# A change to a kernel

A Trainium2 kernel in Tile. Each change is traced through the code before it is run; then its result is given, and at the end why.

## The inputs

From the reference program:

~~~python
kernel_name = 'mk_gnn_preln_d4_gnn_r16_3c1c4b'
~~~

The reference program's inputs, by name, type and shape:

~~~text
x: float32 [3125, 128]
src: int32 [100000]
dst: int32 [100000]
edge_type_16: int32 [100000]
edge_weight: float32 [100000]
L0_gnn_W1: float32 [128, 128]
L0_gnn_a_src1: float32 [4, 32]
L0_gnn_a_dst1: float32 [4, 32]
L0_gnn_b1: float32 [128]
L0_gnn_W2: float32 [128, 128]
L0_gnn_a_src2: float32 [4, 32]
L0_gnn_a_dst2: float32 [4, 32]
L0_gnn_b2: float32 [128]
L1_gnn_weights: float32 [4, 128, 128]
L2_gnn_Wself1: float32 [128, 128]
L2_gnn_Wneigh1: float32 [128, 128]
L2_gnn_b1: float32 [128]
L2_gnn_Wself2: float32 [128, 128]
L2_gnn_Wneigh2: float32 [128, 128]
L2_gnn_b2: float32 [128]
L2_gnn_Wself3: float32 [128, 128]
L2_gnn_Wneigh3: float32 [128, 128]
L2_gnn_b3: float32 [128]
L2_gnn_Wskip1: float32 [128, 128]
L2_gnn_Wskip2: float32 [128, 128]
L2_gnn_g1: float32 [128]
L2_gnn_beta1: float32 [128]
L2_gnn_g2: float32 [128]
L2_gnn_beta2: float32 [128]
L2_gnn_g3: float32 [128]
L2_gnn_beta3: float32 [128]
L2_gnn_a1: float32 []
L2_gnn_a2: float32 []
L2_gnn_a3: float32 []
L3_gnn_edge_emb_W: float32 [16, 32]
L3_gnn_msg_W: float32 [128, 160]
L3_gnn_msg_b: float32 [128]
L3_gnn_upd_W: float32 [128, 128]
L3_gnn_upd_b: float32 [128]
L3_gnn_ln_g: float32 [128]
L3_gnn_ln_b: float32 [128]
~~~

## The kernel

This version passes the check below. Parts that the changes do not touch are left out, as marked.

~~~python
from contextlib import ExitStack
import concourse.bass as bass
import concourse.tile as tile
from concourse import mybir
from concourse._compat import with_exitstack
F32 = mybir.dt.float32
BF16 = mybir.dt.bfloat16
I32 = mybir.dt.int32
U8 = mybir.dt.uint8
FP8 = mybir.dt.float8e4
AF = mybir.ActivationFunctionType
OP = mybir.AluOpType
AX = mybir.AxisListType
PSUM = bass.MemoryType.PSUM
DRAM = bass.MemoryType.DRAM
P = 128
N = 3125
NB = 25
NP = NB * P
TAIL = N - (NB - 1) * P
D = 128
E = 100000
ROWS = -(-E // P)
EP = ROWS * P
NT = 16
ET = 32
HEADS = 4
HC = D // HEADS
KL = 4
NBK = NB * NB
SLOTS = -(-(ROWS + NBK - 1) // 8) * 8
SLOTS3 = -(-(ROWS + NB - 1) // 8) * 8
CH = [(c * 512, min(512, NP - c * 512)) for c in range(-(-NP // 512))]
MOST = 16.0
SPREAD = 60.0
GB = 5
GN = NB // GB
GW = GB * P
F1 = HC + 1
F2 = 2 * F1
CAP = [8, 4, 3, 3] + 15 * [2] + 6 * [1]
N_SLOTS = [NB * c + NB * c % 2 for c in CAP]
BASE = [sum(N_SLOTS[:d]) * P for d in range(NB + 1)]
TABLE = BASE[NB] + 9 * NB * P
EC = 896
# ... lines 46 to 51 stand in the diff
CB = [(q, min(4, NB - q)) for q in range(0, NB, 4)]
def bc(ap, shape):
    return ap.to_broadcast(shape)
def row_bcast(ap, width):
    return bass.AP(tensor=ap.tensor, offset=ap.offset, ap=[[0, P], [1, width]])
class Gnn:
    def __init__(self, ctx, tc, a, out):
        self.tc, self.nc, self.a, self.out = tc, tc.nc, a, out
        self.const = ctx.enter_context(tc.tile_pool(name="const", bufs=1))
        self.fence = {}
        self.dram = ctx.enter_context(tc.tile_pool(name="dram", bufs=1, space=DRAM))
    def constants(self):
        nc, k = self.nc, self.const
        jp = k.tile([P, P], I32, name="jp")
        nc.gpsimd.iota(jp, pattern=[[1, P]], base=0, channel_multiplier=-1)
        self.ident = k.tile([P, P], F32, name="ident")
        nc.vector.tensor_scalar(self.ident, jp, 0.0, None, op0=OP.is_equal)
        self.ident16 = k.tile([P, P], BF16, name="ident16")
        nc.vector.tensor_copy(self.ident16, self.ident)
        self.after = k.tile([P, P], F32, name="after")
        nc.vector.tensor_scalar(self.after, jp, 0.0, None, op0=OP.is_gt)
        self.ones = k.tile([P, P], F32, name="ones")
        nc.vector.memset(self.ones, 1.0)
        self.lane = k.tile([P, P], F32, name="lane")
        nc.gpsimd.iota(self.lane, pattern=[[1, P]], base=0, channel_multiplier=0,
                       allow_small_or_imprecise_dtypes=True)
        self.part = k.tile([P, 1], F32, name="part")
        nc.gpsimd.iota(self.part, pattern=[[1, 1]], base=0, channel_multiplier=1,
                       allow_small_or_imprecise_dtypes=True)
        self.real = k.tile([P, 1], F32, name="real")
        nc.vector.tensor_scalar(self.real, self.part, float(TAIL), None, op0=OP.is_lt)
# ... lines 83 to 90 left out
    def to_block(self, pool, out, value):
        nc = self.nc
        whole = pool.tile(list(value.shape), I32, name="whole")
        nc.vector.tensor_copy(whole, value)
        nc.vector.tensor_scalar(whole, whole, 7, None, op0=OP.arith_shift_right)
        nc.vector.tensor_copy(out, whole)
    def scatter_sorted(self, work, psum, rec, key, nb, dst):
# ... lines 98 to 103 left out
        pre = psum.tile([P, 2, nb], F32, name="pre")
        nc.tensor.matmul(pre[:, 0, :], lhsT=self.after, rhs=tot, start=True, stop=True)
        nc.tensor.matmul(pre[:, 1, :], lhsT=self.ones, rhs=tot, start=True, stop=True)
        both = work.tile([P, 2, nb], F32, name="both")
        nc.vector.tensor_copy(both, pre)
        upto = work.tile([P, nb], F32, name="upto")
# ... lines 110 to 125 left out
    def wait_for(self, ins, other):
        self.tc.add_manual_dep(ins, other.name,
                               mybir.DependencyInfo(mybir.DependencyClass.Sync, mybir.DependencyReason.DATA),
                               reason="rows are in place")
    def read(self, dma, table):
        self.wait_for(dma.ins, self.fence[table.tensor.name])
    def scatter(self, dst, parts, **bounds):
# ... lines 133 to 135 left out
        for idx, rows in parts:
# ... lines 137 to 142 left out
        fence = nc.sync.dma_start(seen, dst[0:1, 0:4])
        for ins in done:
            self.wait_for(fence.ins, ins)
        self.fence[key] = fence.ins
    def sort_edges(self):
        nc, tc, a = self.nc, self.tc, self.a
        self.sorted = self.dram.tile([EP, 4], F32, name="sorted")
        halfway = self.dram.tile([EP, 4], F32, name="halfway")
        counts = self.dram.tile([NB, NB], F32, name="counts")
        with ExitStack() as s:
            work = s.enter_context(tc.tile_pool(name="sort", bufs=1))
            hot = s.enter_context(tc.tile_pool(name="hot", bufs=2))
# ... lines 155 to 188 left out
            self.count = self.slot_pool.tile([P, NBK], F32, name="count")
# ... lines 190 to 195 left out
    def slots(self, pool, work, psum, count, nb, n_slots, extra):
# ... lines 197 to 203 left out
        end = cumsum(count, "end")
# ... lines 205 to 214 left out
        s0 = work.tile([P, nb], F32, name="s0")
# ... lines 216 to 220 left out
        nc.gpsimd.iota(number, pattern=[[1, nb]], base=0, channel_multiplier=0,
                       allow_small_or_imprecise_dtypes=True)
        slot = work.tile([P, groups], F32, name="slot")
        nc.gpsimd.iota(slot, pattern=[[P, groups]], base=0, channel_multiplier=1,
                       allow_small_or_imprecise_dtypes=True)
        names = ["row", "first", "final"] + list(extra)
        got = {m: work.tile([P, groups], F32, name="of_" + m) for m in names}
# ... lines 228 to 237 left out
        row = work.tile([P, groups], I32, name="row")
        nc.vector.tensor_add(got["row"], got["row"], slot)
        nc.vector.tensor_scalar(got["row"], got["row"], float(ROWS - 1), None, op0=OP.min)
        nc.vector.tensor_copy(row, got["row"])
# ... lines 242 to 246 left out
    def spread(self, psum, out, col):
        ps = psum.tile([P, P], F32, name="spread_ps")
        self.nc.tensor.transpose(ps, bc(col, [P, P]), self.ident)
        self.nc.scalar.copy(out, ps)
    def flip(self, psum, out, block):
        ps = psum.tile([P, P], F32, name="spread_ps")
        self.nc.tensor.transpose(ps, block, self.ident)
        self.nc.scalar.copy(out, ps)
    def slot_records(self, hot, row, g):
        r = hot.tile([P, P * 4], F32, name="records")
        self.read(self.nc.gpsimd.indirect_dma_start(
            out=r, out_offset=None, in_=self.sorted.rearrange("(r e) f -> r (e f)", e=P),
            in_offset=bass.IndirectOffsetOnAxis(ap=row[:, g : g + 1], axis=0)), self.sorted)
# ... lines 260 to 271 stand in the diff
            psum = s.enter_context(tc.tile_pool(name="plan_ps", bufs=4, space=PSUM))
            db = work.tile([P, NB, NB], F32, name="db")
            nc.gpsimd.iota(db, pattern=[[P, NB], [0, NB]], base=0, channel_multiplier=0,
                           allow_small_or_imprecise_dtypes=True)
            sb = work.tile([P, NB, NB], F32, name="sb")
            nc.gpsimd.iota(sb, pattern=[[0, NB], [P, NB]], base=0, channel_multiplier=0,
                           allow_small_or_imprecise_dtypes=True)
            to = work.tile([P, NB, NB], F32, name="to")
            nc.gpsimd.iota(to, pattern=[[1, NB], [P * NB, NB]], base=0, channel_multiplier=0,
                           allow_small_or_imprecise_dtypes=True)
            flat = lambda t: t.rearrange("p a b -> p (a b)")
            row, goes_on, ends, got, _ = self.slots(
                k, work, psum, self.count, NBK, SLOTS, {"d": flat(db), "s": flat(sb), "to": flat(to)})
            nc.vector.tensor_scalar(ends, ends, -float(1 << 17), float(1 << 17), op0=OP.mult, op1=OP.add)
            nc.vector.tensor_add(got["to"], got["to"], ends)
            place = work.tile([P, 1], F32, name="place")
            nc.vector.tensor_scalar(place, self.part, float(NB), None, op0=OP.mult)
            for g in range(g1):
                at, cols = slice(g, g + 1), slice(g * P, (g + 1) * P)
                r = self.slot_records(hot, row, g)
                for f, base, table in ((0, "s", self.src_of), (1, "d", self.dst_of), (3, None, self.w_of)):
                    t = hot.tile([P, P], F32, name=f"field{f}")
                    if base:
                        nc.vector.tensor_scalar(t, r[:, :, f], got[base][:, at], None, op0=OP.subtract)
                    else:
                        nc.vector.tensor_copy(t, r[:, :, f])
                    self.flip(psum, table[:, cols], t)
                self.spread(psum, self.on_of[:, cols], goes_on[:, at])
# ... lines 300 to 321 stand in the diff
            row, goes_on, _, got, s_end = self.slots(c, work, psum, count3, NB, SLOTS3, {"d": db})
            final = work.tile([P, NB], F32, name="final3")
            nc.vector.tensor_scalar(final, s_end, -1.0, float(P), op0=OP.add, op1=OP.mult)
            nc.vector.tensor_scalar(self.last3, final, self.part, None, op0=OP.add)
            for g in range(g3):
                at, cols = slice(g, g + 1), slice(g * P, (g + 1) * P)
                r = self.slot_records(hot, row, g)
                t = hot.tile([P, P], F32, name="field_d")
                nc.vector.tensor_scalar(t, r[:, :, 1], got["d"][:, at], None, op0=OP.subtract)
                self.flip(psum, self.dst3_of[:, cols], t)
                u = hot.tile([P, P], F32, name="field_r")
                nc.vector.scalar_tensor_tensor(u, r[:, :, 0], float(NT), r[:, :, 2], op0=OP.mult, op1=OP.add)
                v = hot.tile([P, P], F32, name="from_row")
                self.flip(psum, v, u)
                nc.vector.tensor_copy(self.from3_of[:, cols], v)
                self.spread(psum, self.on3_of[:, cols], goes_on[:, at])
    def build_graph(self):
# ... lines 339 to 341 left out
        with ExitStack() as s:
            hot = s.enter_context(tc.tile_pool(name="build", bufs=3))
# ... lines 344 to 347 left out
            def parts(prev):
# ... lines 349 to 361 left out
                            ps = psum.tile([P, 2, 2 * P], F32, name="ps")
# ... lines 363 to 369 left out
    def load_graph(self, dst, b, weights=False):
        g = self.graph
        one, row = 2 * P, NB * 2 * P
        at, step = (b * one + P, P * row) if weights else (b * P * row, one)
        self.read(self.nc.sync.dma_start(dst, bass.AP(
            tensor=g.tensor, offset=g.offset + at, ap=[[row, P], [step, NB], [1, P]])), g)
    def load(self, pool, name, shape, view=None):
        t = pool.tile(shape, F32, name="w_" + name)
        v = self.a[name]
        self.nc.sync.dma_start(t, v if view is None else view(v))
        return t
    def load_row(self, pool, name, width=D):
        return self.load(pool, name, [P, width], lambda v: row_bcast(v, width))
    def normalise(self, pool, y, x, eps=1e-5):
        nc = self.nc
        mean = pool.tile([P, NB], F32, name="mean")
        nc.vector.tensor_reduce(mean, x, axis=AX.X, op=OP.add)
        nc.vector.tensor_scalar(mean, mean, 1.0 / D, None, op0=OP.mult)
        nc.vector.tensor_tensor(y, x, bc(mean[:, :, None], [P, NB, D]), op=OP.subtract)
        square = pool.tile([P, NB, D], F32, name="square")
        nc.scalar.activation(square, y, AF.Square)
        rstd = pool.tile([P, NB], F32, name="rstd")
        nc.vector.tensor_reduce(rstd, square, axis=AX.X, op=OP.add)
# ... lines 393 to 397 left out
        for row, op in ((gain, OP.mult), (shift, OP.add)):
            self.nc.vector.tensor_tensor(y, y, bc(row[:, None, :], [P, NB, D]), op=op)
    def normal_relu(self, pool, y):
        with self.tc.tile_pool(name="norm", bufs=1) as tmp:
            self.normalise(tmp, y, self.x)
            self.nc.vector.tensor_scalar(y, y, 0.0, None, op0=OP.max)
    def copy(self, i, out, in_):
        if i % 2:
            self.nc.vector.tensor_copy(out, in_)
        else:
            self.nc.scalar.copy(out, in_)
    def to_features(self, psum, out, y):
        for i, (q, n) in enumerate(CB):
            ps = psum.tile([P, 4, P], F32, name="ps4")
# ... lines 412 to 414 left out
    def to_nodes(self, psum, y, x, use=None):
        for i, (q, n) in enumerate(CB):
            ps = psum.tile([P, 4, P], F32, name="ps4")
# ... lines 418 to 425 left out
            ps = psum.tile([P, 4, P], F32, name="ps4")
# ... lines 427 to 433 left out
            ps = psum.tile([P, 4, P], F32, name="ps4")
# ... lines 435 to 437 left out
    def gather_sum(self, stream, psum, y, weights=False):
        nc = self.nc
        ps = psum.tile([P, len(CH), 512], F32, name="ps_sum")
# ... lines 441 to 448 left out
    def survey_graph(self):
# ... lines 450 to 452 left out
        self.inv_col = self.const.tile([P, NB], F32, name="inv_col")
        with ExitStack() as s:
            one = s.enter_context(tc.tile_pool(name="survey", bufs=1))
            stream = s.enter_context(tc.tile_pool(name="survey_g", bufs=3))
# ... lines 457 to 636 left out
    def layer2(self):
        nc, tc = self.nc, self.tc
        with ExitStack() as s:
# ... lines 640 to 649 left out
            def sage(out, yT, i):
# ... lines 651 to 659 left out
                with tc.tile_pool(name="l2_norm", bufs=1) as tmp:
# ... lines 661 to 684 left out
    def layer3(self):
# ... lines 686 to 689 left out
        with ExitStack() as s:
            one = s.enter_context(tc.tile_pool(name="l3", bufs=1))
            h = one.tile([P, NB, D], F32, name="l3_h")
            hT = one.tile([P, NP], F32, name="l3_hT")
            updT = one.tile([D, D], F32, name="updT")
            upd_b, gain, shift = (self.load_row(one, f"L3_gnn_{m}") for m in ("upd_b", "ln_g", "ln_b"))
            with ExitStack() as s2:
                tmp = s2.enter_context(tc.tile_pool(name="l3_w", bufs=1))
                rows = s2.enter_context(tc.tile_pool(name="l3_rows", bufs=3))
                psum = s2.enter_context(tc.tile_pool(name="l3_ps", bufs=4, space=PSUM))
# ... lines 700 to 705 left out
                msgT = tmp.tile([D, D], F32, name="msgT")
                typeT = tmp.tile([ET, D], F32, name="typeT")
                embT = tmp.tile([ET, NT, P], F32, name="embT")
                for out, w, n, m in ((msgT, msg[:, :D], D, D), (updT, upd, D, D), (typeT, msg[:, D:], ET, D),
                                     (embT, emb, ET, NT)):
                    ps = psum.tile([P, 4, P], F32, name="ps4")
# ... lines 712 to 716 left out
                    ps = psum.tile([P, 4, P], F32, name="ps4")
# ... lines 718 to 727 left out
            with ExitStack() as s2:
                hot = s2.enter_context(tc.tile_pool(name="l3_hot", bufs=3))
                acc_pool = s2.enter_context(tc.tile_pool(name="l3_acc", bufs=3))
                psum = s2.enter_context(tc.tile_pool(name="l3_ps2", bufs=6, space=PSUM))
                prev = acc_pool.tile([P, D], F32, name="acc3_0", bufs=1)
                nc.vector.memset(prev, 0.0)
                for k0 in range(0, SLOTS3, per):
                    oh = hot.tile([P, per, P], F32, name="oh3")
# ... lines 736 to 739 left out
                    for j in range(per):
                        k = k0 + j
                        nc.gpsimd.indirect_dma_start(
                            out=m[:, j, :], out_offset=None, in_=table.rearrange("b p t f -> (b p t) f"),
                            in_offset=bass.IndirectOffsetOnAxis(ap=self.from3_of[:, k : k + 1], axis=0))
# ... lines 745 to 751 left out
            with ExitStack() as s2:
                tmp = s2.enter_context(tc.tile_pool(name="l3_end", bufs=1))
                psum = s2.enter_context(tc.tile_pool(name="l3_ps3", bufs=4, space=PSUM))
                agg = tmp.tile([P, NB, D], F32, name="agg")
                for b in range(NB):
                    nc.gpsimd.indirect_dma_start(
                        out=agg[:, b, :], out_offset=None, in_=sums.rearrange("k p f -> (k p) f"),
                        in_offset=bass.IndirectOffsetOnAxis(ap=self.last3[:, b : b + 1], axis=0))
                nc.vector.tensor_tensor(agg, agg, bc(self.inv_col[:, :, None], [P, NB, D]), op=OP.mult)
                aggT = tmp.tile([P, NP], F32, name="l3_aggT")
# ... lines 762 to 772 left out
                nc.sync.dma_start(o[(NB - 1) * P :, :], self.x[:TAIL, NB - 1, :])
class FastGnn(Gnn):
    def constants(self):
        super().constants()
        self.bad = self.const.tile([P, 3 * HEADS], F32, name="bad")
        self.nc.vector.memset(self.bad, 0.0)
    def split3(self, out, of, rest, engine=None):
        nc = self.nc
        engine = engine or nc.gpsimd
        hi, mid, lo = out
        nc.scalar.copy(hi, of)
# ... lines 784 to 796 stand in the diff
            work = s.enter_context(tc.tile_pool(name="place", bufs=1))
            hot = s.enter_context(tc.tile_pool(name="place_hot", bufs=3))
            psum = s.enter_context(tc.tile_pool(name="place_ps", bufs=1, space=PSUM))
            psum2 = s.enter_context(tc.tile_pool(name="place_ps2", bufs=2, space=PSUM))
            tile = lambda name, dt=F32: work.tile([A, EC], dt, name=name)
            rec = placed.tile([P, EK, A, FIELDS], BF16, name="rec")
            whole = E // EC
            rest = E - whole * EC
            raw = {}
            loads = (("dst", I32, NP, 0, nc.sync), ("src", I32, 0, 0, nc.scalar), ("edge_weight", F32, 0.0, 0, nc.sync),
                     ("edge_type_16", I32, 0, 0, nc.scalar), ("dst_next", I32, NP, 1, nc.sync))
# ... lines 808 to 829 left out
            db, sb, pair, unit = tile("db"), tile("sb"), tile("pair"), tile("unit")
# ... lines 831 to 844 left out
            row = psum.tile([P, P], F32, name="ps_small")
            nc.tensor.transpose(row[:, :A], bc(db[:, :1], [A, P]), self.ident[:A, :A])
            before = work.tile([A, A], F32, name="before")
# ... lines 848 to 853 left out
            cap, base, step = tile("cap"), tile("base"), tile("step")
# ... lines 855 to 866 left out
            left, wrong = tile("left"), work.tile([A, 2], F32, name="wrong")
            d0, d1 = tile("d0"), tile("d1")
# ... lines 869 to 889 left out
            lane, level = tile("lane_f"), tile("level_f")
# ... lines 891 to 902 left out
            for q, n in ((0, 4), (4, EK - 4)):
                ps = psum2.tile([P, 4, A], F32, name="ps_idx")
                for j in range(n):
                    nc.tensor.transpose(ps[:, j, :], lane[:, (q + j) * P : (q + j + 1) * P], self.ident[:A, :A])
                V.tensor_copy(idx[:, q : q + n], ps[:, :n])
            w = raw["edge_weight"]
            parts = [tile(f"w16_{i}", BF16) for i in range(3)]
            self.split3(parts, w, tile("rest"), V)
            of_i = tile("of_i", I32)
            fields = [(WT + i, p) for i, p in enumerate(parts)]
            for f, name in ((SL, "src"), (DL, "dst")):
                t = tile(f"field{f}", BF16)
# ... lines 915 to 923 stand in the diff
                    nc.tensor.transpose(ps[:, j, :], t[:, j * P : (j + 1) * P], self.ident16[:A, :A])
                nc.scalar.copy(rec[:, :, :, f], ps)
            key = self.table.tensor.name
            self.placed = []
            for c in range(ROWS):
                p, k = divmod(c, EK)
                st = nc.gpsimd.indirect_dma_start(
                    out=self.table, out_offset=bass.IndirectOffsetOnAxis(ap=idx[:, k, p : p + 1], axis=0),
                    in_=rec[:, k, p, :], in_offset=None)
                tc.declare_no_dep(st.ins, group=key, reason="each row has a place of its own")
                tc.add_to_no_dep_group(key, st.ins)
                self.placed.append(st.ins)
            sums = work.tile([A, NB], F32, name="sums")
            for d in range(NB):
                V.tensor_scalar(left, db, d + 0.5, None, op0=OP.is_lt, op1=OP.add, accum_out=sums[:, d : d + 1])
            ps = psum.tile([P, P], F32, name="ps_small")
# ... lines 940 to 964 stand in the diff
            hot = s.enter_context(tc.tile_pool(name="build_hot", bufs=2))
            out = s.enter_context(tc.tile_pool(name="build_out", bufs=2))
            psum = s.enter_context(tc.tile_pool(name="build_ps", bufs=3, space=PSUM))
            ps_keys = s.enter_context(tc.tile_pool(name="build_keys", bufs=2, space=PSUM))
            lane = one.tile([P, P, 2], BF16, name="lane16")
            nc.vector.tensor_copy(lane, bc(self.lane[:, :, None], [P, P, 2]))
            minus = one.tile([P, 1], F32, name="minus_most")
            nc.vector.memset(minus, -MOST)
            above = one.tile([P, NB * len(CB)], F32, name="above")
            for db in range(NB):
                cap = CAP[db]
                n_slots = N_SLOTS[db]
                halves = -(-n_slots // P)
                rows = n_slots // halves
                r = slots.tile([P, 2, P, FIELDS], BF16, name="slots")
                ld = nc.sync.dma_start(r[:rows, :halves], self.table[BASE[db] : BASE[db + 1]].rearrange(
                    "(a s e) f -> s a e f", a=halves, e=P))
                need = self.placed[: ENDS[db]]
                for ins in need:
                    self.wait_for(ld.ins, ins)
                tc.declare_no_dep(ld.ins, group=self.table.tensor.name, keep=need, reason="its edges are in these")
                w_out = out.tile([P, NB, P], F32, name="w_out")
                keys = ps_keys.tile([P, WT + 3, N_SLOTS[0]], BF16, name="keys")
                for a in range(halves):
# ... lines 989 to 994 stand in the diff
                    wide = [P, h, P, 2]
                    key = lambda f: bc(keys[:, f, x0 : x0 + 2 * h].rearrange("p (a b) -> p a b", b=2)[:, :, None, :], wide)
                    oh_s, oh_d = (hot.tile([P, BATCH // 2, P, 2], BF16, name=m) for m in ("oh_s", "oh_d"))
                    oh_w = hot.tile([P, 3, BATCH // 2, P, 2], BF16, name="oh_w")
                    for oh, f in ((oh_s, SL), (oh_d, DL)):
                        nc.vector.tensor_tensor(oh[:, :h], bc(lane[:, None], wide), key(f), op=OP.is_equal)
                    for t in range(3):
                        nc.vector.tensor_tensor(oh_w[:, t, :h], oh_s[:, :h], key(WT + t), op=OP.mult)
                    for x in range(k):
                        sb, c = divmod(x0 + x, cap)
# ... lines 1005 to 1010 left out
                        of = (slice(None), x // 2, slice(None), x % 2)
# ... lines 1012 to 1024 left out
    def load_graph(self, dst, b, weights=False):
        self.nc.sync.dma_start(dst.rearrange("p b s -> p (b s)"), self.weights[b])
    def attention(self, y, suffix):
        nc, tc = self.nc, self.tc
        with ExitStack() as s:
# ... lines 1030 to 1032 left out
            parts = one.tile([P, NB, HEADS, 3, F2], BF16, name="parts")
            bias = self.load_row(one, f"L0_gnn_b{suffix}")
            with ExitStack() as s2:
                tmp = s2.enter_context(tc.tile_pool(name="gat_h", bufs=1))
# ... lines 1037 to 1091 left out
            with ExitStack() as s2:
                tmp = s2.enter_context(tc.tile_pool(name="gat_r", bufs=1))
# ... lines 1094 to 1102 left out
                    rest = tmp.tile([P, GB, HEADS, F2], F32, name="rest")
                    self.split3([parts[:, at, :, i] for i in range(3)], r, rest)
            with ExitStack() as s2:
                stream = s2.enter_context(tc.tile_pool(name="gat_c", bufs=8))
# ... lines 1107 to 1127 left out
                        row = rows.tile([P, GW], F32, name="row")
# ... lines 1129 to 1163 left out
        with tc.tile_pool(name="l0", bufs=1) as one:
# ... lines 1165 to 1171 left out
    def layer1(self):
        nc, tc = self.nc, self.tc
        with ExitStack() as s:
# ... lines 1175 to 1191 left out
            with tc.tile_pool(name="l1_ps", bufs=4, space=PSUM) as psum, tc.tile_pool(name="l1_first", bufs=1) as tmp:
# ... lines 1193 to 1196 left out
            stream = s.enter_context(tc.tile_pool(name="l1_g", bufs=3))
# ... lines 1198 to 1221 left out
    def layer2(self):
        nc, tc = self.nc, self.tc
        last = 3 * D
        with ExitStack() as s:
# ... lines 1226 to 1244 left out
            def prepare(g, i):
# ... lines 1246 to 1248 left out
                    ps = psum.tile([P, 4, P], F32, name="ps_t")
# ... lines 1250 to 1268 left out
                rest = tmp.tile([P, GB, D], F32, name="rest")
                self.split3([parts[:, at, k * D : (k + 1) * D] for k in range(3)], z, rest)
            def finish(g, i):
                at = slice(g * GB, (g + 1) * GB)
                t = own[:, at]
                wide = lambda row: bc(row[:, None, :], [P, GB, D])
                each = lambda v: bc(v[:, :, None], [P, GB, D])
                mean = tmp.tile([P, GB], F32, name="mean")
                nc.vector.tensor_reduce(mean, t, axis=AX.X, op=OP.add)
                nc.vector.tensor_scalar(mean, mean, 1.0 / D, None, op0=OP.mult)
                nc.vector.tensor_tensor(t, t, each(mean), op=OP.subtract)
                square = tmp.tile([P, GB, D], F32, name="square")
                nc.scalar.activation(square, t, AF.Square)
                rstd = tmp.tile([P, GB], F32, name="rstd")
                nc.vector.tensor_reduce(rstd, square, axis=AX.X, op=OP.add)
                nc.vector.tensor_scalar(rstd, rstd, 1.0 / D, 1e-5, op0=OP.mult, op1=OP.add)
                nc.scalar.activation(rstd, rstd, AF.Sqrt)
                nc.vector.reciprocal(rstd, rstd)
                nc.vector.tensor_tensor(t, t, each(rstd), op=OP.mult)
                nc.vector.tensor_tensor(t, t, wide(rows["g", i]), op=OP.mult)
                nc.vector.tensor_tensor(t, t, wide(rows["beta", i]), op=OP.add)
                below = tmp.tile([P, GB, D], F32, name="square")
                nc.vector.tensor_scalar(below, t, 0.0, rows["a", i], op0=OP.min, op1=OP.mult)
                nc.vector.scalar_tensor_tensor(t, t, 0.0, below, op0=OP.max, op1=OP.add)
                if i < 2:
                    nc.vector.tensor_add(y[:, at], t, skip[i][:, at])
                    if i == 0:
                        nc.gpsimd.tensor_tensor(skip[1][:, at], skip[1][:, at], t, op=OP.add)
                else:
                    nc.vector.tensor_add(self.x[:, at], self.x[:, at], t)
            self.normal_relu(one, y)
            tmp = s.enter_context(tc.tile_pool(name="l2_tmp", bufs=2))
            for g in range(GN):
                prepare(g, 0)
            for i in range(3):
                n = last + (i == 0)
                ready = []
                for g in range(GN):
                    for db in range(g * GB, (g + 1) * GB):
                        ps = ps_sum.tile([P, 512], F32, name="ps_agg")
                        for sb in range(NB):
                            nc.tensor.matmul(ps[:, :n], lhsT=self.counts[:, sb, db * P : (db + 1) * P], rhs=parts[:, sb, :n],
                                             start=(sb == 0), stop=(sb == NB - 1))
                        inv = self.inv_col[:, db : db + 1]
                        if i == 0:
                            nc.vector.tensor_scalar(inv, ps[:, last : last + 1], 1.0, None, op0=OP.max)
                            nc.vector.reciprocal(inv, inv)
                        t = tmp.tile([P, D], F32, name="agg_t")
                        nc.vector.tensor_reduce(t, ps[:, :last].rearrange("p (s f) -> p f s", s=3), axis=AX.X, op=OP.add)
                        nc.vector.scalar_tensor_tensor(own[:, db, :], t, inv, own[:, db, :], op0=OP.mult, op1=OP.add)
                    finish(g, i)
                if i < 2:
# ... lines 1321 to 1326 stand in the diff
        nc.vector.tensor_reduce(got, self.bad, axis=AX.X, op=OP.add)
        whole = pool.tile([1, 1], I32, name="whole")
        with tc.tile_pool(name="general_ps", bufs=1, space=PSUM) as psum:
            ps = psum.tile([P, 1], F32, name="ps_got")
            nc.tensor.matmul(ps, lhsT=self.ones, rhs=got, start=True, stop=True)
            one = pool.tile([1, 1], F32, name="one")
            nc.vector.tensor_scalar(one, ps[:1], 0.5, None, op0=OP.is_gt)
            nc.vector.tensor_copy(whole, one)
        return nc.values_load(whole, min_val=0, max_val=1)
@with_exitstack
def kernel_body(ctx, tc, a, out):
    flag = ctx.enter_context(tc.tile_pool(name="flag", bufs=1))
    with ExitStack() as s:
        g = FastGnn(s, tc, a, out)
        g.constants()
        with ExitStack() as keep:
            with tc.tile_pool(name="placed", bufs=1) as placed:
# ... lines 1344 to 1350 stand in the diff
        g.layer3()
        general = g.is_general(flag)
    with tc.If(general > 0):
        with ExitStack() as s:
            g = Gnn(s, tc, a, out)
            g.constants()
            with tc.tile_pool(name="slots", bufs=1) as g.slot_pool:
                g.sort_edges()
# ... lines 1359 to 1395 left out
~~~

## The check

Each version is built for the chip and then run in the instruction-level simulator with its race detector on. The run must end, and the outputs must be finite and agree with the reference within bounds. A version can fail by a data race, a semaphore race, a deadlock, NaN or inf, wrong values, a read of memory that it has not written, or a refusal by the build. The simulator fills memory that was never written with NaN and refuses most reads of bytes that still belong to an earlier tile. Tile gives a tile its slot at its first write; tiles of one tag take their slots in the order in which the code first writes them, while other ready work may be reordered; a deadlock over slots is found when the kernel is built.

## Change 1, to the kernel above

~~~diff
--- before.py
+++ after.py
@@ -46,6 +46,8 @@
 EPART = -(-E // EC)
 EK = EC // P
 ENDS = [min(ROWS, int((E * min(1.0, (d + 1) * P / N) ** 0.5 + 720) / P) + 1) for d in range(NB)]
+LOW = [0] + [max(0, int((E * (d * P / N) ** 0.5 - 720) / P)) for d in range(1, NB)]
+WIDE = 4
 FIELDS = 8
 BATCH = 16
 SL, DL, WT, TYPE = 0, 1, 2, 5
@@ -260,12 +262,17 @@
         return r.rearrange("p (e f) -> p e f", f=4)
     def plan_slots(self):
         nc, tc, k = self.nc, self.tc, self.slot_pool
-        g1 = -(-SLOTS // P)
+        g1, g3 = -(-SLOTS // P), -(-SLOTS3 // P)
         self.src_of = k.tile([P, g1 * P], F32, name="src_of")
         self.dst_of = k.tile([P, g1 * P], F32, name="dst_of")
         self.w_of = k.tile([P, g1 * P], F32, name="w_of")
         self.on_of = k.tile([P, g1 * P], F32, name="on_of")
         self.to_of = k.tile([P, g1 * P], I32, name="to_of")
+        c = self.const
+        self.dst3_of = c.tile([P, g3 * P], F32, name="dst3_of")
+        self.on3_of = c.tile([P, g3 * P], F32, name="on3_of")
+        self.from3_of = c.tile([P, g3 * P], I32, name="from3_of")
+        self.last3 = c.tile([P, NB], I32, name="last3")
         with ExitStack() as s:
             work = s.enter_context(tc.tile_pool(name="plan", bufs=1))
             hot = s.enter_context(tc.tile_pool(name="plan2", bufs=2))
@@ -300,22 +307,12 @@
                 t = hot.tile([P, P], F32, name="to_row")
                 self.spread(psum, t, got["to"][:, at])
                 nc.vector.tensor_scalar(self.to_of[:, cols], t, place, None, op0=OP.add)
-        self.plan_rows()
-    def counts_of_blocks(self, pool):
-        t = pool.tile([P, NB], F32, name="count3")
-        self.nc.vector.tensor_reduce(t, self.count.rearrange("p (a b) -> p a b", b=NB), axis=AX.X, op=OP.add)
-        return t
-    def plan_rows(self):
-        nc, tc, c, g3 = self.nc, self.tc, self.const, -(-SLOTS3 // P)
-        self.dst3_of = c.tile([P, g3 * P], F32, name="dst3_of")
-        self.on3_of = c.tile([P, g3 * P], F32, name="on3_of")
-        self.from3_of = c.tile([P, g3 * P], I32, name="from3_of")
-        self.last3 = c.tile([P, NB], I32, name="last3")
         with ExitStack() as s:
             work = s.enter_context(tc.tile_pool(name="plan3", bufs=1))
             hot = s.enter_context(tc.tile_pool(name="plan4", bufs=2))
             psum = s.enter_context(tc.tile_pool(name="plan3_ps", bufs=4, space=PSUM))
-            count3 = self.counts_of_blocks(work)
+            count3 = work.tile([P, NB], F32, name="count3")
+            nc.vector.tensor_reduce(count3, self.count.rearrange("p (a b) -> p a b", b=NB), axis=AX.X, op=OP.add)
             db = work.tile([P, NB], F32, name="db3")
             nc.gpsimd.iota(db, pattern=[[P, NB]], base=0, channel_multiplier=0,
                            allow_small_or_imprecise_dtypes=True)
@@ -784,13 +781,12 @@
         engine.tensor_tensor(rest, of, hi, op=OP.subtract)
         nc.scalar.copy(mid, rest)
         engine.tensor_tensor(lo, rest, mid, op=OP.subtract)
-    def counts_of_blocks(self, pool):
-        return self.count3
     def place_edges(self, placed):
         nc, tc, a = self.nc, self.tc, self.a
         self.table = self.dram.tile([TABLE, FIELDS], BF16, name="table")
-        self.sorted = self.dram.tile([EP, 4], F32, name="sorted")
-        self.count3 = self.const.tile([P, NB], F32, name="count3")
+        self.types = self.dram.tile([1, EPART * EC], BF16, name="types")
+        self.src_of = self.const.tile([P, EPART, EK], I32, name="src_of")
+        self.dst_of = self.const.tile([P, EPART, EK], F32, name="dst_of")
         n_pair = (NB + 1) // 2
         A = EPART
         with ExitStack() as s:
@@ -915,9 +911,9 @@
                 whole_of(of_i, raw[name], OP.bitwise_and, 127)
                 nc.scalar.copy(t, of_i)
                 fields.append((f, t))
-            t = tile("field_type", BF16)
-            nc.scalar.copy(t, raw["edge_type_16"])
-            fields.append((TYPE, t))
+            t_type = tile("field_type", BF16)
+            nc.scalar.copy(t_type, raw["edge_type_16"])
+            fields.append((TYPE, t_type))
             for f, t in fields:
                 ps = psum2.tile([P, EK, A], BF16, name="ps_rec")
                 for j in range(EK):
@@ -940,25 +936,29 @@
             nc.tensor.matmul(ps[:, :NB], lhsT=self.ones[:A], rhs=sums, start=True, stop=True)
             upto = work.tile([P, NB], F32, name="upto")
             V.tensor_copy(upto, ps[:, :NB])
-            V.tensor_copy(self.count3[:, :1], upto[:, :1])
-            V.tensor_sub(self.count3[:, 1:], upto[:, 1:], upto[:, : NB - 1])
+            beyond = work.tile([P, 2, NB], F32, name="beyond")
+            V.memset(beyond, 0.0)
             for d in range(NB):
-                V.tensor_scalar(upto[:, d : d + 1], upto[:, d : d + 1], float(ENDS[d] * P), None, op0=OP.is_gt)
-            V.tensor_reduce(self.bad[:, :1], upto, axis=AX.X, op=OP.add)
-            rows = work.tile([A, EC, 4], F32, name="rows")
-            nc.scalar.copy(rows[:, :, 0], raw["src"])
-            nc.scalar.copy(rows[:, :, 1], raw["dst"])
-            nc.scalar.copy(rows[:, :, 2], raw["edge_type_16"])
-            nc.scalar.copy(rows[:, :, 3], w)
-            full = EP // EC
-            nc.sync.dma_start(self.sorted[: full * EC].rearrange("(p c) f -> p c f", c=EC), rows[:full])
-            end = nc.sync.dma_start(self.sorted[full * EC :][None], rows[full : full + 1, : EP - full * EC])
-            self.fence[self.sorted.tensor.name] = end.ins
+                V.tensor_scalar(beyond[:, 0, d : d + 1], upto[:, d : d + 1], float(ENDS[d] * P), None, op0=OP.is_gt)
+                if d >= WIDE:
+                    V.tensor_scalar(beyond[:, 1, d : d + 1], upto[:, d - 1 : d], float(LOW[d] * P), None, op0=OP.is_lt)
+            V.tensor_reduce(self.bad[:, :1], beyond.rearrange("p i d -> p (i d)"), axis=AX.X, op=OP.add)
+            nc.sync.dma_start(self.types.rearrange("o (p c) -> (o p) c", c=EC), t_type)
+            s0 = tile("s0")
+            nc.scalar.copy(s0, raw["src"])
+            for out, of in ((self.src_of, s0), (self.dst_of, d0)):
+                for q, n in ((0, 4), (4, EK - 4)):
+                    ps = psum2.tile([P, 4, A], F32, name="ps_idx")
+                    for j in range(n):
+                        nc.tensor.transpose(ps[:, j, :], of[:, (q + j) * P : (q + j + 1) * P], self.ident[:A, :A])
+                    nc.scalar.copy(out.rearrange("p a k -> p k a")[:, q : q + n], ps[:, :n])
     def build_blocks(self, counts):
         nc, tc = self.nc, self.tc
         self.inv_col = self.const.tile([P, NB], F32, name="inv_col")
         self.counts = counts.tile([P, NB, NP], FP8, name="counts8")
         self.weights = self.dram.tile([NB, P, NP], F32, name="weights")
+        self.wide = self.dram.tile([2, sum(N_SLOTS[:WIDE]) * P], BF16, name="wide")
+        self.wide_dl = self.const.tile([P, sum(N_SLOTS[:WIDE])], BF16, name="wide_dl")
         with ExitStack() as s:
             one = s.enter_context(tc.tile_pool(name="build", bufs=1))
             slots = s.enter_context(tc.tile_pool(name="build_s", bufs=2))
@@ -989,6 +989,14 @@
                     for f in range(WT + 3):
                         nc.tensor.transpose(keys[:, f, a * rows : (a + 1) * rows], r[:rows, a, :, f],
                                             self.ident16[:rows, :rows])
+                if db < WIDE:
+                    at = sum(N_SLOTS[:db])
+                    rowed = slots.tile([P, 2, 2, P], BF16, name="rowed")
+                    for i, f in enumerate((SL, TYPE)):
+                        nc.scalar.copy(rowed[:rows, i, :halves], r[:rows, :halves, :, f])
+                        nc.scalar.dma_start(self.wide[i, at * P : (at + n_slots) * P].rearrange(
+                            "(a s e) -> s a e", a=halves, e=P), rowed[:rows, i, :halves])
+                    nc.scalar.copy(self.wide_dl[:, at : at + n_slots], keys[:, DL, :n_slots])
                 for x0 in range(0, n_slots, BATCH):
                     k = min(BATCH, n_slots - x0)
                     h = k // 2
@@ -1321,6 +1329,202 @@
                     for g in range(GN):
                         prepare(g, i + 1)
             self.clear_tail()
+    def layer3(self):
+        nc, tc = self.nc, self.tc
+        V = nc.vector
+        pre = self.dram.tile([NP, D], F32, name="pre")
+        PIECE = 16
+        with ExitStack() as s:
+            one = s.enter_context(tc.tile_pool(name="l3", bufs=1))
+            h = one.tile([P, NB, D], F32, name="l3_h")
+            pre3 = one.tile([P, NB, 3, D], BF16, name="pre3")
+            type3 = one.tile([3 * ET, D], BF16, name="type3")
+            updT = one.tile([D, D], F32, name="updT")
+            upd_b, gain, shift = (self.load_row(one, f"L3_gnn_{m}") for m in ("upd_b", "ln_g", "ln_b"))
+            of32_i = one.tile([3 * ET, 1], I32, name="of32_i")
+            of32 = one.tile([3 * ET, 1], F32, name="of32")
+            nc.gpsimd.iota(of32_i, pattern=[[0, 1]], base=0, channel_multiplier=1)
+            V.tensor_scalar(of32_i, of32_i, ET - 1, None, op0=OP.bitwise_and)
+            V.tensor_copy(of32, of32_i)
+            fin = s.enter_context(tc.tile_pool(name="l3_fin", bufs=2))
+            def normal(y, x, n):
+                each = lambda v: bc(v[:, :n, None], [P, n, D])
+                mean = fin.tile([P, GB], F32, name="mean")
+                V.tensor_reduce(mean[:, :n], x, axis=AX.X, op=OP.add)
+                V.tensor_scalar(mean, mean, 1.0 / D, None, op0=OP.mult)
+                V.tensor_tensor(y, x, each(mean), op=OP.subtract)
+                square = fin.tile([P, GB, D], F32, name="square")[:, :n]
+                nc.scalar.activation(square, y, AF.Square)
+                rstd = fin.tile([P, GB], F32, name="rstd")
+                V.tensor_reduce(rstd[:, :n], square, axis=AX.X, op=OP.add)
+                V.tensor_scalar(rstd[:, :n], rstd[:, :n], 1.0 / D, 1e-5, op0=OP.mult, op1=OP.add)
+                nc.scalar.activation(rstd[:, :n], rstd[:, :n], AF.Sqrt)
+                V.reciprocal(rstd[:, :n], rstd[:, :n])
+                V.tensor_tensor(y, y, each(rstd), op=OP.mult)
+            with ExitStack() as s2:
+                tmp = s2.enter_context(tc.tile_pool(name="l3_w", bufs=1))
+                two = s2.enter_context(tc.tile_pool(name="l3_two", bufs=2))
+                psum = s2.enter_context(tc.tile_pool(name="l3_ps", bufs=4, space=PSUM))
+                msg = self.load(tmp, "L3_gnn_msg_W", [D, D + ET])
+                upd = self.load(tmp, "L3_gnn_upd_W", [D, D])
+                emb = self.load(tmp, "L3_gnn_edge_emb_W", [NT, ET])
+                msg_b = self.load_row(tmp, "L3_gnn_msg_b")
+                msgT = tmp.tile([D, D], F32, name="msgT")
+                typeT = tmp.tile([ET, D], F32, name="typeT")
+                embT = tmp.tile([ET, 3, ET], F32, name="embT")
+                V.memset(embT, 0.0)
+                for out, w, n, m in ((msgT, msg[:, :D], D, D), (updT, upd, D, D), (typeT, msg[:, D:], ET, D),
+                                     (embT, emb, ET, NT)):
+                    ps = psum.tile([P, 4, P], F32, name="ps4")
+                    nc.tensor.transpose(ps[:n, 0, :m], w, self.ident[:m, :m])
+                    got = ps[:n, 0, :m]
+                    if out is embT:
+                        V.tensor_copy(embT[:, :, :NT], bc(got[:, None, :], [ET, 3, NT]))
+                    else:
+                        V.tensor_copy(out, got)
+                ps = psum.tile([P, 4, P], F32, name="ps4")
+                nc.tensor.matmul(ps[: 3 * ET, 0, :], lhsT=embT.rearrange("p i t -> p (i t)"), rhs=typeT, start=True, stop=True)
+                whole, rest = (tmp.tile([3 * ET, D], F32, name=m) for m in ("whole_t", "rest_t"))
+                V.tensor_tensor(whole, ps[: 3 * ET, 0, :], msg_b[: 3 * ET], op=OP.add)
+                parts = [tmp.tile([3 * ET, D], BF16, name=f"type_part{i}") for i in range(3)]
+                self.split3(parts, whole, rest, V)
+                for i, part in enumerate(parts):
+                    V.tensor_copy(type3[i * ET : (i + 1) * ET], part[i * ET : (i + 1) * ET])
+                for g in range(GN):
+                    at = slice(g * GB, (g + 1) * GB)
+                    normal(h[:, at], self.x[:, at], GB)
+                    V.tensor_scalar(h[:, at], h[:, at], 0.0, None, op0=OP.max)
+                    hT = two.tile([P, GB, P], F32, name="l3_hT")
+                    own = two.tile([P, GB, D], F32, name="own")
+                    for q, n in ((0, 4), (4, 1)):
+                        ps = psum.tile([P, 4, P], F32, name="ps4")
+                        for j in range(n):
+                            nc.tensor.transpose(ps[:, j, :], h[:, g * GB + q + j, :], self.ident)
+                        nc.scalar.copy(hT[:, q : q + n], ps[:, :n])
+                        ps = psum.tile([P, 4, P], F32, name="ps4")
+                        for j in range(n):
+                            nc.tensor.matmul(ps[:, j, :], lhsT=hT[:, q + j, :], rhs=msgT, start=True, stop=True)
+                        nc.scalar.copy(own[:, q : q + n], ps[:, :n])
+                    nc.sync.dma_start(pre[g * GB * P : (g + 1) * GB * P].rearrange("(b p) f -> p b f", p=P), own)
+                    rest = two.tile([P, GB, D], F32, name="rest")
+                    self.split3([pre3[:, at, i] for i in range(3)], own, rest, V)
+                    V.tensor_tensor(h[:, at], h[:, at], bc(upd_b[:, None, :], [P, GB, D]), op=OP.add)
+            got = s.enter_context(tc.tile_pool(name="l3_got", bufs=6))
+            hot = s.enter_context(tc.tile_pool(name="l3_hot", bufs=3))
+            line = s.enter_context(tc.tile_pool(name="l3_line", bufs=2))
+            psum = s.enter_context(tc.tile_pool(name="l3_ps2", bufs=2, space=PSUM))
+            ps_one = s.enter_context(tc.tile_pool(name="l3_ps1", bufs=1, space=PSUM))
+            keys = ps_one.tile([P, 512], F32, name="keys")
+            def finish(d, ps):
+                agg = fin.tile([P, D], F32, name="agg")
+                nc.scalar.activation(agg, ps, AF.Copy, scale=self.inv_col[:, d : d + 1])
+                ps = psum.tile([P, 4, P], F32, name="ps_m")
+                nc.tensor.transpose(ps[:, 0, :], agg, self.ident)
+                aggT = fin.tile([P, P], F32, name="aggT")
+                nc.scalar.copy(aggT, ps[:, 0, :])
+                nc.tensor.matmul(ps[:, 1, :], lhsT=aggT, rhs=updT, start=True, stop=True)
+                V.tensor_tensor(h[:, d], h[:, d], ps[:, 1, :], op=OP.add)
+            def leave(a, b):
+                t = h[:, a:b]
+                normal(t, t, b - a)
+                for row, op in ((gain, OP.mult), (shift, OP.add)):
+                    V.tensor_tensor(t, t, bc(row[:, None, :], [P, b - a, D]), op=op)
+                x = self.x[:, a:b]
+                V.tensor_add(x, x, t)
+                whole = min(b, NB - 1)
+                if whole > a:
+                    nc.sync.dma_start(self.out[a * P : whole * P].rearrange("(b p) f -> p b f", p=P), self.x[:, a:whole])
+                if b == NB:
+                    nc.sync.dma_start(self.out[(NB - 1) * P :, :], self.x[:TAIL, NB - 1, :])
+            def type_hot(row, n):
+                t = line.tile([3 * ET, PIECE, P], BF16, name="type_row")
+                nc.sync.dma_start(t[:, :n], bc(row, [3 * ET, n * P]).rearrange("p (a e) -> p a e", e=P))
+                out = line.tile([3 * ET, PIECE, P], BF16, name="type_hot")
+                V.tensor_scalar(out[:, :n], t[:, :n], of32, None, op0=OP.is_equal)
+                return out
+            def products():
+                for d in range(WIDE):
+                    at = sum(N_SLOTS[:d])
+                    n_slots = CAP[d] * NB
+                    of = keys[:, 200 * (d % 2) :][:, :n_slots]
+                    nc.scalar.copy(of, self.wide_dl[:, at : at + n_slots])
+                    agg = ps_one.tile([P, D], F32, name="agg_wide")
+                    for x0 in range(0, n_slots, PIECE):
+                        n = min(PIECE, n_slots - x0)
+                        a = (at + x0) * P
+                        row = line.tile([P, PIECE, P], BF16, name="src_row")
+                        nc.sync.dma_start(row[:, :n], bc(self.wide[0:1, a : a + n * P], [P, n * P]).rearrange(
+                            "p (a e) -> p a e", e=P))
+                        src_hot = line.tile([P, PIECE, P], BF16, name="src_hot")
+                        V.tensor_scalar(src_hot[:, :n], row[:, :n], self.part, None, op0=OP.is_equal)
+                        typ = type_hot(self.wide[1:2, a : a + n * P], n)
+                        for y0 in range(0, n, 4):
+                            k = min(4, n - y0)
+                            oh = hot.tile([P, 4, P], F32, name="oh_wide")
+                            V.tensor_tensor(oh[:, :k], bc(self.lane[:, None, :], [P, k, P]),
+                                            bc(of[:, x0 + y0 : x0 + y0 + k, None], [P, k, P]), op=OP.is_equal)
+                            ps = psum.tile([P, 4, P], F32, name="ps_m")
+                            for j in range(k):
+                                for i in range(3):
+                                    nc.tensor.matmul(ps[:, j, :], lhsT=src_hot[:, y0 + j, :],
+                                                     rhs=pre3[:, (x0 + y0 + j) // CAP[d], i], start=(i == 0), stop=False)
+                                nc.tensor.matmul(ps[:, j, :], lhsT=typ[:, y0 + j, :], rhs=type3, start=False, stop=True)
+                            m = hot.tile([P, 4, D], F32, name="m_wide")
+                            nc.scalar.activation(m[:, :k], ps[:, :k], AF.Relu)
+                            for j in range(k):
+                                x = x0 + y0 + j
+                                nc.tensor.matmul(agg, lhsT=oh[:, j, :], rhs=m[:, j, :], start=(x == 0), stop=(x == n_slots - 1))
+                            yield
+                    finish(d, agg)
+                leave(0, WIDE)
+            def fetches():
+                agg, of = {}, {}
+                flat = lambda t: t.rearrange("p a k -> p (a k)")
+                left = list(range(WIDE, NB))
+                gone = WIDE
+                for c0 in range(LOW[WIDE], ROWS, PIECE):
+                    n = min(PIECE, ROWS - c0)
+                    typ = type_hot(self.types[:, c0 * P : (c0 + n) * P], n)
+                    for y0 in range(0, n, 4):
+                        k = min(4, n - y0)
+                        a = c0 + y0
+                        m = got.tile([P, 4, D], F32, name="m_far")
+                        for j in range(k):
+                            nc.gpsimd.indirect_dma_start(
+                                out=m[:, j, :], out_offset=None, in_=pre,
+                                in_offset=bass.IndirectOffsetOnAxis(ap=flat(self.src_of)[:, a + j : a + j + 1], axis=0))
+                        ps = psum.tile([P, 4, P], F32, name="ps_t")
+                        for j in range(k):
+                            nc.tensor.matmul(ps[:, j, :], lhsT=typ[:, y0 + j, :], rhs=type3, start=True, stop=True)
+                        V.tensor_tensor(m[:, :k], ps[:, :k], m[:, :k], op=OP.add)
+                        nc.scalar.activation(m[:, :k], m[:, :k], AF.Relu)
+                        for d in list(left):
+                            lo, hi = max(a, LOW[d]), min(a + k, ENDS[d])
+                            if lo >= hi:
+                                continue
+                            if d not in agg:
+                                agg[d] = psum.tile([P, D], F32, name="agg_far")
+                                of[d] = keys[:, 320 + 96 * (d % 2) :][:, : ENDS[d] - LOW[d]]
+                                V.tensor_scalar(of[d], flat(self.dst_of)[:, LOW[d] : ENDS[d]], float(-d * P), None, op0=OP.add)
+                            oh = hot.tile([P, 4, P], F32, name="oh_far")
+                            r = hi - lo
+                            V.tensor_tensor(oh[:, :r], bc(self.lane[:, None, :], [P, r, P]),
+                                            bc(of[d][:, lo - LOW[d] : hi - LOW[d], None], [P, r, P]), op=OP.is_equal)
+                            for c in range(lo, hi):
+                                nc.tensor.matmul(agg[d], lhsT=oh[:, c - lo, :], rhs=m[:, c - a, :],
+                                                 start=(c == LOW[d]), stop=(c == ENDS[d] - 1))
+                            if hi == ENDS[d]:
+                                finish(d, agg.pop(d))
+                                left.remove(d)
+                                if d + 1 - gone == GB or d >= NB - 2:
+                                    leave(gone, d + 1)
+                                    gone = d + 1
+                        yield
+            both = [products(), fetches()]
+            while both:
+                for steps in list(both):
+                    if next(steps, both) is both:
+                        both.remove(steps)
     def is_general(self, pool):
         nc, tc = self.nc, self.tc
         got = pool.tile([P, 1], F32, name="got")
@@ -1344,7 +1548,6 @@
                 g.place_edges(placed)
                 counts = keep.enter_context(tc.tile_pool(name="counts", bufs=1, side="right"))
                 g.build_blocks(counts)
-            g.plan_rows()
             g.layer0()
             g.layer1()
             g.layer2()
~~~

### Trace

1. Hunks in order.
- Constants `LOW` and `WIDE = 4`.
- `plan_slots`: `plan_rows` is folded in, and its four const tiles are declared earlier.
- `place_edges`: `sorted` and `count3` go. New are DRAM `types` and const `src_of`, `dst_of` of shape [P, EPART, EK], with EPART = ceil(100000/896) = 112 and EK = 7.
- The type tile is renamed `t_type`.
- New `beyond` check, the `types` store, and transposes of `s0` and `d0` through tag `ps_idx`.
- `build_blocks`: DRAM `wide`, const `wide_dl`, tile `rowed`, copies for db < 4.
- New `FastGnn.layer3`: PSUM pools `l3_ps`, `l3_ps2`, `l3_ps1`, PSUM tile `keys`, generators `products` and `fetches`.
- The `g.plan_rows()` call is removed.

2. General path. The folded code writes `count3` from `self.count` under the same names and in the same order. The removed fence on `sorted` had one printed reader, `slot_records`, which the fast path no longer calls.

3. `place_edges`. `beyond` is memset before its partial writes. `t_type` is [112, 896], which matches `types`. `ps_idx` keeps its shape of 4×112×4 = 1792 bytes, one bank. `d0` is written in lines 869 to 889, which are left out, so its content at this point cannot be stated. Column a·7+k of the flattened `src_of` is edge row c, as in `divmod(c, EK)`; c ≤ 781 < 784.

4. `build_blocks`. N_SLOTS[:4] = 200, 100, 76, 76, which sums to 452. For db = 0, halves = 2 and rows = 100; for the others halves = 1. `rowed[:rows, i, :halves]` is written just before its DMA. `wide_dl` is filled over 0..200, 200..300, 300..376 and 376..452, which covers it fully.

5. Set-up of `layer3`. `fin` is opened before the `s2` pools, so the stack order holds. `embT` is zeroed and then filled in columns :16. The matmul has K = 32, M = 96, N = 128. `msg_b[:96]` is added with one PSUM input. The `type3` copies start at partitions 0, 32 and 64 on both sides. The first `normal` calls use n = GB = 5, so every column of `mean` is written before it is scaled.

6. PSUM banks in the second phase. `l3_ps2` has tags `ps_m`, `ps_t` and `agg_far` at 2 slots each, 6 banks. `l3_ps1` has `keys` and `agg_wide`, 2 banks. The total is 8 of 8, with `l3_ps` already closed.

7. Operands in `keys`. It is F32, so the ScalarE and VectorE writes have a 4-byte dtype, as the Trainium skill page "PSUM — Partial Sum Buffer" requires. Each `is_equal` takes `lane` from SBUF and one PSUM input. ScalarE and VectorE touch the same bank within one tile, and Tile serialises such pairs.

8. Do the two generators overlap in `keys`? `products` uses columns 0..200 (d = 0), 200..300 (d = 1), 0..75 (d = 2), 200..275 (d = 3). `fetches` starts at 320 or 416. With 128/3125 = 0.04096:
- LOW[4] = int((40477−720)/128) = 310; ENDS[4] = int((45255+720)/128)+1 = 360; width 50, columns 320..370.
- LOW[5] = 347; ENDS[5] = int((49574+720)/128)+1 = 393; width 46, columns 416..462.
- LOW[6] = 381.
All ranges are disjoint and stay below 512. Block 6 overwrites 320.. at row 381, after block 4 ended at 360.

9. Can three `agg_far` tiles be live on 2 slots? That needs LOW[d+2] < ENDS[d]. The gap narrows with d. For d = 22, ENDS[22] = int((97061+720)/128)+1 = 764 and LOW[24] = int((99148−720)/128) = 768. Block 22 closes in trip a = 762, and block 24 opens in trip a = 766. For d = 21, ENDS[21] = int((94927+720)/128)+1 = 748 and LOW[23] = int((97061−720)/128) = 752, again in different trips. Inside one trip `left` runs upward, so d finishes before d+2 opens. ENDS[23] = 781 and ENDS[24] = 782 = ROWS, so every group reaches `stop`. No slot cycle forms here.

10. Accumulation groups. In `products` each j of `ps_m` runs start, two more matmuls and stop before the next j starts, so clearing the bank's bits harms no open group. `agg_wide` and each `agg_far` have a bank of their own. In `finish`, `ps[:, 0]` and `ps[:, 1]` are single writes. `agg_wide` has one slot, released after the `finish` read, which does not depend on the next d.

11. Calls of `leave`. `products` has 50+25+19+19 = 113 yields, with pieces of 16, and then calls `leave(0, 4)`. `fetches` covers rows 310..782, 472 rows, 118 trips with a = 310+4t. With `gone = 4` the calls are `leave(4, 9)`, `(9, 14)`, `(14, 19)`, `(19, 24)` at d = 23, and `(24, 25)`. So n takes the values 5, 5, 5, 4, 5, 1 in trace order. `leave(0, 4)` is traced on round 114, near row 762, after d = 18 has closed and before d = 23.

12. Does `normal` hold for n < GB? The lines are:
`mean = fin.tile([P, GB], F32, name="mean")`
`V.tensor_reduce(mean[:, :n], x, axis=AX.X, op=OP.add)`
`V.tensor_scalar(mean, mean, 1.0 / D, None, op0=OP.mult)`
The reduce writes n columns, and the scale reads all 5. In `leave(0, 4)` column 4 of the new tile, bytes 16..20 of each partition, has not been written under this tile. The tag `mean` has 2 slots in `fin`. Eight earlier calls (five in set-up, three in `leave`) filled all 5 columns of both slots. Those bytes therefore still belong to an earlier `mean` tile, and the simulator refuses such a read. The `rstd` lines are all sliced `[:, :n]`, and `square` is sliced at allocation, so only this line reads too wide. `leave(24, 25)` repeats it with columns 1..4. The stale columns never reach the result, because `each` slices `[:, :n]`; the fault is the read itself, on every schedule.

13. Remaining places. The gather from `pre` reads a DRAM pool tile written by five DMAs, with no manual fence. The base `layer3` gathers from `table` in the same way with no fence in the printed lines, but its writes are left out; a pool tile falls under Tile's dependency tracking. `types` and `wide` are pool tiles read by plain DMAs. `wide` copies rows of `self.table`, whose initialisation is left out. The `types` reads end at 782·128 = 100096 ≤ 100352. SBUF in `layer3`: `h` 12.5 KiB, `pre3` 18.75 KiB, `l3_line` 4 tags × 2 × 4 KiB = 32 KiB, `l3_hot` 18 KiB, `l3_got` 12 KiB, which is far from the limit.

14. Weighing. PSUM banks, slot counts and operand rules close, so the build is expected to succeed. A wrong `d0` or an unordered gather rests on unseen lines and would show late or only possibly. The wide read of `mean` in `leave(0, 4)` is certain from the printed lines, and it comes before any output comparison. The forecast is a refused read of bytes that still hold an earlier tile's data.

Verdict before the run: it reads memory that it has not written, or goes out of bounds (chance of passing: 5 in 100).

### Result

The version read memory that it had not written, or went out of bounds.

~~~text
RuntimeError: Attempt to read data for sbuf tensor mean_31067 (id: 2887) accessed memory that's potentially conflicting with
  - mean_28531 (line 1352, id: 2595)
~~~

## Trying a fix

Step 12 found it. Line 1352 of the message, given with mean_28531 (id 2595), is the `mean = fin.tile` line; mean_31067 (id 2887) is a later tile of that tag, read too wide. The scale needs the slice `[:, :n]`, which cures every short call.

~~~diff
--- before.py
+++ after.py
@@ -1352,5 +1352,5 @@
                 mean = fin.tile([P, GB], F32, name="mean")
                 V.tensor_reduce(mean[:, :n], x, axis=AX.X, op=OP.add)
-                V.tensor_scalar(mean, mean, 1.0 / D, None, op0=OP.mult)
+                V.tensor_scalar(mean[:, :n], mean[:, :n], 1.0 / D, None, op0=OP.mult)
                 V.tensor_tensor(y, x, each(mean), op=OP.subtract)
                 square = fin.tile([P, GB, D], F32, name="square")[:, :n]
~~~

Reduce, scale and subtraction now touch the same n columns, for n of 5, 4 and 1, and the `rstd` lines were sliced already. No tile, slot or bank is added. What may still show is a wrong value that the refusal hid: `d0` and the fill of empty table slots, whose `DL` and `TYPE` the wide blocks now use, rest on left-out lines. Both are likely sound, so a pass is expected. Chance of passing: 82 in 100.

The patched version passed the check.

The pass confirms the cause and the forecast for the simulator (not run on a chip). The patch cures the fault: the scale now reads only the n columns that the reduce wrote, so the short calls need no further edit. It gives up no overlap and no part of the change, and adds no order. The forecast's "likely sound" on `d0` and the fill of empty table slots was a guess at left-out lines.

## Why change 1 failed

The deciding rule is the check's, as the message shows: the simulator refuses most reads, a VectorE `tensor_scalar`'s among them, of bytes that a tile has not yet written when they are read through it while they still belong to an earlier tile. The passing kernel has the same unsliced scale in `normalise` and `finish`, where `tensor_reduce(mean, ...)` fills the whole tile first.

By the code only the checker objects: the stale columns are scaled inside the tile's own slot and reach no output (not run on a chip).

The trace in hindsight. The verdict was right. Step 12 decided it, using the call widths 5, 5, 5, 4, 5, 1 from step 11. Which short call raised the message is not shown; `leave(0, 4)` is likely, as it is traced before `leave(24, 25)`. Step 3 on `d0`, and step 13 on the initialisation of `self.table` and the unfenced gather from `pre`, rested on left-out lines or on Tile's tracking. The patched version differs in the one scale line only, so the gather's order, the 8 PSUM banks of step 6 and the two `agg_far` slots of step 9 are settled for the build and the simulator. The values in `d0` and in empty table slots are settled only if the branch under `tc.If(general > 0)` was not taken, which the result does not show.

To carry over. When a new helper allocates a tile at full width and is called with a smaller n, list the n of every call and check that each read of the tile, in-place scales included, stays within the columns already written through that tile.
